# A change to a kernel

A Trainium2 kernel in raw Bass. Each change is traced through the code before it is run; then its result is given, and at the end why.

## The inputs

From the reference program:

~~~python
kernel_name = 'mk_vit_tower_cls_d1_tok_img2048_r4_435e9f'
~~~

The reference program's inputs, by name, type and shape:

~~~text
x: float32 [8, 256, 64, 2]
cls_tok: float32 [1, 1, 512]
L0_tok_log_dt: float32 [256]
L0_tok_B_ri: float32 [256, 64, 2]
L0_tok_inv_A_real: float32 [256, 64]
L0_tok_A_imag: float32 [256, 64]
L0_attn_Wq: float32 [512, 512]
L0_attn_bq: float32 [512]
L0_attn_Wk: float32 [512, 512]
L0_attn_bk: float32 [512]
L0_attn_Wv: float32 [512, 512]
L0_attn_bv: float32 [512]
L0_attn_Wo: float32 [512, 512]
L0_attn_bo: float32 [512]
L0_attn_spiral_weight: float32 [16]
L0_attn_helix_rotation: float32 [512]
L0_ffn_router_w: float32 [512, 8]
L0_ffn_router_b: float32 [8]
L0_ffn_expert_w: float32 [8, 512, 512]
L0_ffn_expert_b: float32 [8, 512]
L0_ffn_out_w: float32 [512, 512]
L0_ffn_out_b: float32 [512]
~~~

## The kernel

This version passes the check below. Parts that the changes do not touch are left out, as marked.

~~~python
from contextlib import ExitStack
import concourse.bass as bass
from concourse import mybir
F32 = mybir.dt.float32
F32R = mybir.dt.float32r
ALU = mybir.AluOpType
ACT = mybir.ActivationFunctionType
AX_X = mybir.AxisListType.X
P = 128
BANK = 512
EPS = 1e-5
TWO_PI_HI = 6.28125
# ... lines 13 to 15 left out
def vit_tower_kernel(nc, x, cls_tok, log_dt, B_ri, inv_A_real, A_imag, Wq, bq, Wk, bk, Wv, bv, Wo, bo,
                     spiral, rot, router_w, router_b, expert_w, expert_b, out_w, out_b, out):
    NB, NH_SSM, NS, _ = x.shape
    D = Wq.shape[0]
    NHEAD = spiral.shape[0]
    DH = D // NHEAD
    NE = router_w.shape[1]
    KC = D // P
# ... lines 24 to 26 left out
    KEYS = BODY + 1
# ... lines 28 to 30 left out
    NBP = D // NA
# ... lines 32 to 36 left out
    TURNS = LOW_TURNS + 2 * PIECES
    TILES = NB * HALVES
    CLS = TILES
    HB = 16
    GROUP = NB // 2
    CHUNKS = HALVES * 2 * 2
    SEL = 2
    NT = TILES + 1
    Y_RING = 4
    USED = -(-SEL * NB * KEYS // P)
    COLS = NT * SEL
    SLOTS = (SEL * NB * KEYS + NE * (P - 1)) // P
# ... lines 49 to 57 stand in the diff
    FIRST_BANKS = (4, 5, 6, 7, 4, 5, 6, 7)
    UNITS = KC * HALVES
    assert S2 == P and NBP * NA == D and NB * NA == 64 and HALVES == 2 and DH == 32
    with ExitStack() as whole:
        def sb(scope, name, shape, dt=F32):
            return scope.enter_context(nc.sbuf_tensor(name, shape, dt))
        def sem(name):
            return whole.enter_context(nc.semaphore(name))
        ps = whole.enter_context(nc.psum_tensor("ps", [P, 8, BANK], F32))
        ident = sb(whole, "ident", [P, P])
        with ExitStack() as in_routing:
            of_place = sb(in_routing, "of_place", [P, COLS, P], F32R)
            of_tile = sb(in_routing, "of_tile", [P, COLS, 2, SLOTS], F32R)
            chosen = sb(in_routing, "chosen", [P, PAD + COLS, NE])
            cum_a = sb(in_routing, "cum_a", [P, PAD + COLS, NE])
            cum_b = sb(in_routing, "cum_b", [P, PAD + COLS, NE])
        with ExitStack() as to_end:
            ow_hi = sb(to_end, "ow_hi", [P, KC, D], F32R)
            with ExitStack() as as_loaded:
                ow = sb(as_loaded, "ow", [P, KC, D])
            ow_lo = sb(to_end, "ow_lo", [P, KC, D], F32R)
            y_rows = sb(to_end, "y_rows", [P, Y_RING, SEL, D])
        with ExitStack() as in_startup:
            zs = sb(in_startup, "zs", [P, NZ, HALVES, 2, NS])
            zt = sb(in_startup, "zt", [P, NZ, HALVES, 2, NS])
            sb(in_startup, "unused", [P, D])
            w_pow = sb(in_startup, "w_pow", [P, HALVES, 2, NA, 2, NS])
            mask = sb(in_startup, "mask", [P, KC, P])
        tok = sb(whole, "tok", [P, TILES + 1, D])
# ... lines 87 to 93 left out
        before = sb(whole, "before", [P, P])
# ... lines 95 to 98 left out
        tile_of = sb(whole, "tile_of", [P, COLS])
# ... lines 100 to 106 left out
        def turned_matrix(name):
            high = sb(attn, f"{name}T_hi", [P, KC, D], F32R)
            with ExitStack() as as_loaded:
                raw = sb(as_loaded, f"{name}_raw", [P, KC, D])
            return raw, high, sb(attn, f"{name}T_lo", [P, KC, D], F32R)
# ... lines 112 to 122 left out
        u_sb = sb(attn, "u_sb", [P, D])
# ... lines 124 to 133 left out
        with ExitStack() as early:
# ... lines 135 to 144 left out
            cls_in = sb(early, "cls_in", [P, D])
            xhat_c = sb(early, "xhat_c", [P, D])
# ... lines 147 to 156 left out
        v_row = sb(mk, "v_row", [P, D])
        mk.close()
        slots = [ring[:, 0], ring[:, 1], r_low[:, :, :, :].rearrange("p (w m) s n -> p w m s n", w=2)]
# ... lines 160 to 169 left out
        xhat = sb(at, "xhat", [P, HALVES, D])
# ... lines 171 to 174 left out
        v_sb = sb(at, "v_sb", [P, HALVES, D])
        with ExitStack() as in_first_batch:
            vblk_hi = sb(in_first_batch, "vblk_hi", [P, KC, P], F32R)
            vblk_lo = sb(in_first_batch, "vblk_lo", [P, KC, P], F32R)
            bo_row = sb(in_first_batch, "bo_row", [1, D])
# ... lines 180 to 193 left out
        ones = sb(at, "ones", [P, HALVES, HPC])
        qblk_hi = sb(at, "qblk_hi", [P, KC, P], F32R)
        qblk_lo = sb(at, "qblk_lo", [P, KC, P], F32R)
        late = ExitStack()
        prb = sb(late, "prb", [P, 2, HPC, KPAD])
        pts = sb(late, "pts", [P, NHEAD, HALVES, KPAD])
        h_ob = sb(late, "h_ob", [P, HALVES, D])
        ob = sb(late, "ob", [P, D])
        late.close()
        oc_hi, oc_lo = qblk_hi, qblk_lo
        attn.close()
        ffn = whole
# ... lines 206 to 214 stand in the diff
            lgT = sb(in_front, "lgT", [P, 2, BANK])
        rows = sb(ffn, "rows", [P, 4, D])
        ew_hi = sb(ffn, "ew_hi", [P, NE, KC, D], F32R)
        with ExitStack() as in_front:
            xnT = sb(in_front, "xnT", [P, 2, KC, BANK])
        with ExitStack() as in_routing:
# ... lines 221 to 226 stand in the diff
        token_of = sb(ffn, "token_of", [P, SLOTS], mybir.dt.uint32)
        expert_of = sb(ffn, "expert_of", [P, SLOTS], mybir.dt.int32)
        stc = sb(ffn, "stc", [P, 6])
        mvc = sb(ffn, "mvc", [P, 2])
        rsc = sb(ffn, "rsc", [P, 2, HALVES])
        logits = sb(ffn, "logits", [P, NT, NE])
        top8 = sb(ffn, "top8", [P, NT, 8])
        idx8 = sb(ffn, "idx8", [P, NT, 8], mybir.dt.uint32)
        idxf = sb(ffn, "idxf", [P, NT, SEL])
        spread = sb(ffn, "spread", [P, 3, NT])
        row_count = sb(ffn, "row_count", [P, NE])
        tiles_to = sb(ffn, "tiles_to", [P, 2, 4 + NE])
        first_slot = sb(ffn, "first_slot", [P, NE])
        slotf = sb(ffn, "slotf", [P, COLS])
        slot_tile = sb(ffn, "slot_tile", [P, COLS])
        slot_place = sb(ffn, "slot_place", [P, COLS])
# ... lines 243 to 247 left out
        h_early = sb(ffn, "h_early", [P, EARLY_H, D])
        signals = {
            "pool_cls_zeroed": "the class tile's rows are zero",
            "pool_u_zeroed": "the class value's rows are zero",
            "pool_angle_step": "a step of the angles' chain",
            "pool_angles": "angles, then the scales and biases of q and k",
# ... lines 254 to 260 left out
            "pool_key_col": "four heads' probabilities of the class key, for a token tile",
# ... lines 262 to 265 left out
            "pool_out_bias": "a tile with the output bias added, to be kept for the end",
# ... lines 267 to 270 left out
            "act_cls_x": "high, then low part of the class row's column",
            "act_cls_value": "the class value's row, then high and low part of its column",
            "act_bias_high": "high part of v's bias, then its negative",
# ... lines 274 to 279 left out
            "act_tokens_kept": "token values of four channels, half of their rows",
            "act_xT_high": "high part of a turned tile",
            "act_qk_high": "high part of q or k of a chunk",
            "act_exp": "four heads' exponentials and their sums, for a token tile",
            "act_cls_exp": "the class query's",
            "act_pT_kept": "two heads' P^T of a token tile",
            "act_v_kept": "v of a tile",
            "act_oT_high": "high part of four heads' output",
            "act_xnT_kept": "a turned token tile of even number",
            "act_logitsT_kept": "logits of four tiles, experts on partitions",
            "act_places": "the slots' tiles times the tokens' places",
            "act_route_exp": "the exponentials of the gates",
            "act_expert_high": "high part of an expert's matrix",
            "act_slotT_high": "high part of a turned tile of slots",
            "act_gelu": "results of a tile of slots",
            "act_out_w_high": "high part of the output matrix",
# ... lines 296 to 301 left out
            "dve_r_upper": "two products of the table's upper half",
            "dve_l_product": "two products of coefficient and power, for a batch",
# ... lines 304 to 307 left out
            "dve_spread": "the class query spread over the heads, then the class rows' output",
            "dve_max": "two heads' maxima, for a token tile",
            "dve_recip": "four heads' reciprocal sums, for a token tile",
            "dve_normed": "four heads' probabilities, for a token tile",
            "dve_cls_max": "the class query's maxima",
            "dve_cls_step": "a step of the class query's probabilities",
            "dve_cls_pT": "the class query's probabilities, keys on partitions",
            "dve_key_probs": "the class key's probabilities, heads on partitions",
            "dve_oT_low": "low part of four heads' output",
            "dve_residual": "a tile after attention",
            "dve_attn_done": "the class rows after attention: all of it is done",
            "dve_stats2": "a step of the second norm's statistics",
            "dve_xn": "a token tile after the second norm",
            "dve_xnT_kept": "a turned token tile of odd number",
            "dve_route_step": "a step of the routing",
            "dve_logits": "logits of four tiles with the bias",
# ... lines 324 to 330 stand in the diff
            "dve_stores_used": "how many stores of slots hold a token's result",
            "dve_expert_low": "low part of an expert's matrix",
            "dve_slotT_low": "low part of a turned tile of slots",
            "dve_bias_added": "an expert's bias added",
            "dve_out_w_low": "low part of the output matrix",
            "dve_combined": "a step of gating and adding: two a tile",
            "dve_combT_low": "low part of a turned combined tile",
            "dve_out": "a finished tile",
            "pe_w_turned": "a chunk of a turned matrix of attention",
            "pe_w_rest": "such a chunk less its high part",
            "pe_cls_x": "the class row's column, then it less its high part",
            "pe_table_turned": "a bank of turned tables",
            "pe_tokens": "token values of four channels, half of their rows",
            "pe_x_turned": "a turned tile",
            "pe_qk": "q or k of a chunk",
            "pe_cls_value": "the class value's row, its column, then that less its high part",
            "pe_u": "the class value and biases through Wo",
            "pe_scores": "four heads' scores, for a token tile",
# ... lines 349 to 351 left out
            "pe_p_turned": "two heads' P^T of a token tile",
# ... lines 353 to 355 left out
            "pe_cls_projected": "the class rows through Wo",
            "pe_xn_turned": "a turned token tile",
            "pe_logitsT": "logits of four tiles, experts on partitions",
            "pe_logits": "a tile's logits",
            "pe_ranks": "entries in earlier rows, and in all rows",
            "pe_token_of": "tile and place of every slot's token",
            "pe_slot_turned": "a turned tile of slots",
            "pe_expert": "a tile of slots through its expert",
# ... lines 364 to 369 left out
            "loaded_vectors": "biases of q, k and v",
            "loaded_wq": "Wq",
            "loaded_wk": "Wk",
            "loaded_wv": "Wv",
            "loaded_wo": "Wo",
            "loaded_bo": "bo",
            "loaded_cls": "the class token",
            "loaded_cls_row": "the class token, for its norm",
            "loaded_tokens0": "the first batch's tokens",
            "loaded_near": "the tokens of the rest of the first channels",
            "loaded_far": "the tokens of the other channels",
# ... lines 381 to 387 stand in the diff
        }
        s = {name: sem(name) for name in signals}
        st_h = [sem(f"stored_h{i}") for i in range(2)]
# ... lines 391 to 399 stand in the diff
        xn_dram = nc.dram_tensor("xn_dram", [NT * P, D], F32).ap()
        y_slots = nc.dram_tensor("y_slots", [(SLOTS + SEL) * P, D], F32).ap()
        def store_rows(engine, n, q):
            first, at = (n // 2 - 2) * GROUP * NA, q * 32 + n % 2 * HB
            engine.dma_start(tok1_dram[first:first + GROUP * NA, at:at + HB, :],
                             so[q * 32:(q + 1) * 32, n % 2, :].rearrange("r (h b) -> r h b", h=HB)).then_inc(s_row[n % 2], 16)
        def of_end(t):
            return h_early[:, t, :] if t < EARLY_H else h_late[:, t - EARLY_H, :]
        def tiles_in_pairs(engine, step):
            step(0, 0, True)
            step(1, 1, True)
# ... lines 411 to 413 left out
            step(NT - 1, 0, False)
# ... lines 415 to 417 left out
        def _(sp):
            whole.enter_context(nc.allow_non_contiguous_dma(reason="a few hundred words of parameters"))
            sp.dma_start(cls_in[0:NB, :], cls_tok[0, :, :].broadcast_to([NB, D])).then_inc(s["loaded_cls_row"], 16)
# ... lines 421 to 438 left out
            for i in range(USED, SLOTS):
                sp.dma_start(y_slots[i * P:(i + 1) * P, :], u_sb[:, :]).then_inc(ld_ew[NE - 1], 16)
# ... lines 441 to 456 left out
            for n in range(4):
                sp.wait_ge(s["act_tokens_kept"], n + 1)
                sp.dma_start(tok0_dram[:, n * HB:(n + 1) * HB, :], so[:, n % 2, :].rearrange("r (h b) -> r h b", h=HB)
                             ).then_inc(s_row[n % 2], 16)
            for row in s_row:
# ... lines 462 to 465 left out
            for g in range(2, 4):
# ... lines 467 to 470 left out
                for row in s_row:
# ... lines 472 to 475 left out
            sp.dma_start(ob[:, :], out_b.rearrange("(a n) -> a n", a=1).broadcast_to([P, D])
                         ).then_inc(s["loaded_out_bias"], 16)
            sp.wait_ge(s["pool_cls_zeroed"], 1)
            sp.dma_start(tok[0:NB, CLS, :], cls_tok[0, :, :].broadcast_to([NB, D])).then_inc(s["loaded_cls"], 16)
            def load_expert(e):
                sp.dma_start(ew[:, e, :, :], expert_w[e].rearrange("(k p) d -> p k d", p=P)
                             ).then_inc(ld_ew[e], 16)
            def keep_h(m, st):
                sp.wait_ge(s["pool_out_bias"], 2 * m + st + 1)
                sp.dma_start(h_dram[st * NB + m], h_ob[:, st, :]).then_inc(st_h[st], 16)
# ... lines 486 to 508 left out
                load_expert(e)
            keep_h(NB - 1, 1)
            for st in range(HALVES):
                keep_xn(NB - 1, st)
            sp.wait_ge(s["pool_out_bias"], NT)
            sp.dma_start(h_dram[CLS], h_ob[:, 0, :]).then_inc(st_h[0], 16)
            sp.wait_ge(s["dve_xn"], NT)
            sp.dma_start(xn_dram[CLS * P:, :], tok[:, CLS, :]).then_inc(s["stored_xn"], 16)
            sp.wait_ge(s["pe_logits"], NT)
            sp.wait_ge(st_h[0], 16 * (NB + 2))
            sp.wait_ge(st_h[1], 16 * (NB + 1))
            sp.dma_start(eb[:, :, :].rearrange("p e d -> p (e d)"),
# ... lines 521 to 538 stand in the diff
                else:
                    sp.dma_start(out[:, 0, :], of_end(t)[0:NB]).then_inc(s["stored_out"], 16)
            for done in st_y:
                sp.wait_ge(done, 16 * SLOTS // 2)
            sp.wait_ge(s["stored_out"], (TILES + 1) * 16)
        @block.gpsimd
        def _(pool):
            pool.memset(u_sb[:, :], 0.0).then_inc(s["pool_u_zeroed"], 1)
            nc.gpsimd.memset(ident[:, :], 0.0).then_inc(s["pool_identity"], 1)
            pool.wait_ge(s["pool_identity"], 1)
            nc.gpsimd.affine_select(out=ident[:, :], in_=ident[:, :], compare_op=ALU.not_equal, fill=1.0, base=0,
                                    pattern=[[-1, P]], channel_multiplier=1).then_inc(s["pool_identity"], 1)
# ... lines 551 to 557 left out
            pool.iota(tile_of[:, :], pattern=[[1, NT], [0, SEL]], base=0, channel_multiplier=0,
# ... lines 559 to 572 left out
            pool.tensor_scalar(valid[:, 1:2], valid[:, 0:1], 1.0, None, ALU.subtract).then_inc(s["pool_routing_const"], 1)
# ... lines 574 to 596 left out
            link(pool.tensor_scalar(turns[:, :, :], turns[:, :, :], ROUND_MAGIC, None, ALU.subtract))
# ... lines 598 to 687 left out
            pool.wait_ge(s["pe_xn_turned"], NT)
            pool.wait_ge(s["stored_xn"], 16 * NT)
# ... lines 690 to 692 left out
            for i in range(SLOTS):
                if i >= 2:
                    pool.wait_ge(s["pe_slot_turned"], i - 1)
                pool.indirect_dma_start(
                    out=rows[:, i % 2, :], out_offset=None, in_=xn_dram,
                    in_offset=bass.IndirectOffsetOnAxis(ap=token_of[:, i:i + 1], axis=0)).then_inc(got_x[i % 2], 16)
            pool.wait_ge(s["dve_stores_used"], 1)
            stored = pool.value_load(stores_used[0:1, 0:1], min_val=8 * USED, max_val=8 * SLOTS)
# ... lines 701 to 703 left out
            for t in range(NT):
                if t >= Y_RING:
                    pool.wait_ge(s["dve_combined"], 2 * (t - Y_RING + 1))
                for k in range(SEL):
                    pool.indirect_dma_start(
                        out=y_rows[:, t % Y_RING, k, :], out_offset=None, in_=y_slots,
                        in_offset=bass.IndirectOffsetOnAxis(ap=slot_of[:, SEL * t + k:SEL * t + k + 1], axis=0)
                        ).then_inc(got_y[t % Y_RING], 16)
        @block.scalar
        def _(act):
# ... lines 714 to 719 left out
            act.activation(nident[:, :], ident[:, :], ACT.Copy, scale=-1.0).then_inc(s["act_neg_ident"], 1)
            class_column = ps[:, 4, 0:KC * NB].rearrange("p (k t) -> p k t", k=KC)[:, :, 0:2]
            def w_high(n, dst):
                for ic in range(KC):
                    act.wait_ge(s["pe_w_turned"], n * KC + ic + 1)
                    act.activation(dst[:, ic, :], ps[:, W_BANK[n] + ic, :], ACT.Copy).then_inc(s["act_w_high"], 1)
            def w_low(n, dst):
                for ic in range(KC):
                    act.wait_ge(s["pe_w_rest"], n * KC + ic + 1)
                    act.activation(dst[:, ic, :], ps[:, W_BANK[n] + ic, :], ACT.Copy).then_inc(s["act_w_low"], 1)
            def w_scale(raw, scale):
                for o in range(KC):
                    act.activation(raw[:, o, :], raw[:, o, :], ACT.Copy, scale=scale[:, o:o + 1]
# ... lines 733 to 737 left out
            act.activation(xc_hi[:, :, :], class_column, ACT.Copy).then_inc(s["act_cls_x"], 1)
            w_low(1, woT_lo)
            act.wait_ge(s["pe_cls_x"], 2)
            act.activation(xc_lo[:, :, :], class_column, ACT.Copy).then_inc(s["act_cls_x"], 1)
# ... lines 742 to 747 left out
            act.activation(v_row[0:2, :], ps[0:2, 7, :], ACT.Copy).then_inc(s["act_cls_value"], 1)
# ... lines 749 to 753 left out
            act.activation(bvc_hi[:, :], bv_col[:, :], ACT.Copy).then_inc(s["act_bias_high"], 1)
# ... lines 755 to 757 left out
            act.activation(bvc_neg[:, :], bvc_hi[:, :].bitcast(F32), ACT.Copy, scale=-1.0).then_inc(s["act_bias_high"], 1)
            value = ps[:, 5, 0:2 * KC].rearrange("p (k t) -> p k t", k=KC)
            def value_high():
                act.wait_ge(s["pe_cls_value"], 2)
                act.activation(vc_hi[:, :, :], value, ACT.Copy).then_inc(s["act_cls_value"], 1)
                act.wait_ge(s["pool_head_mask"], 1)
                act.wait_ge(s["act_cls_value"], 2)
                for ci in range(KC):
                    act.activation(vblk_hi[:, ci, :], mask[:, ci, :], ACT.Copy, scale=vc_hi[:, ci, 0:1].bitcast(F32)
                                   ).then_inc(s["act_vblk"], 1)
            def value_low():
                act.wait_ge(s["pe_cls_value"], 3)
                act.activation(vc_lo[:, :, :], value, ACT.Copy).then_inc(s["act_cls_value"], 1)
                act.wait_ge(s["act_cls_value"], 3)
                for ci in range(KC):
                    act.activation(vblk_lo[:, ci, :], mask[:, ci, :], ACT.Copy, scale=vc_lo[:, ci, 0:1]
                                   ).then_inc(s["act_vblk"], 1)
            def value_bias():
                act.wait_ge(s["act_vblk"], 2 * KC)
                act.wait_ge(s["act_bias_high"], 2)
                act.activation(vblk_hi[:, :, NHEAD:NHEAD + 1], bvc_hi[:, :].bitcast(F32).unsqueeze(2), ACT.Copy
# ... lines 779 to 782 left out
            def keep_u():
                for k in range(SEL):
                    act.wait_ge(st_h[k], 16)
                act.wait_ge(ld_ew[NE - 1], 16 * (SLOTS - USED))
                act.wait_ge(s["pe_u"], 1)
                act.activation(u_sb[0:32, :], ps[0:32, 5, :], ACT.Copy).then_inc(s["act_u"], 1)
            def turned(n, dst, col):
                act.wait_ge(s["pe_table_turned"], n + 1)
                act.activation(dst[:, :, col:col + 4], ps[:, n % 4, :].rearrange("p (q h) -> p h q", q=4),
                               ACT.Copy).then_inc(s["act_table_kept"], 1)
# ... lines 793 to 800 left out
            def keep_tokens(*chunks):
                for n in chunks:
                    g = n // 2
                    act.wait_ge(s["pe_tokens"], n + 1)
                    if n >= 2:
                        act.wait_ge(s_row[n % 2], 16 * (n // 2 if n < 6 else 6))
                    for k in range(2):
                        e = act.activation(so[:, n % 2, k * BANK:(k + 1) * BANK], ps[:, 4 + 2 * (n % 2) + k, :], ACT.Copy)
# ... lines 809 to 823 left out
            def hi_xT(n, bank, st):
                act.wait_ge(s["pe_x_turned"], n + 1)
                act.activation(xT_hi[:, :, st * P:st * P + P], ps[:, bank, :].rearrange("p (k t) -> p k t", k=KC),
                               ACT.Copy).then_inc(s["act_xT_high"], 1)
            act.activation(xT_hi[:, :, BODY:KPAD], xc_hi[:, :, :].bitcast(F32), ACT.Copy).then_inc(s["act_xT_high"], 1)
# ... lines 829 to 846 left out
            def keep_pt(c, u, b):
# ... lines 848 to 850 left out
                act.activation(pts[:, slot:slot + 2, :, st * P:(st + 1) * P],
                               ps[:, 4, :].rearrange("p (h t s) -> p h t s", h=2, t=HALVES),
                               ACT.Copy).then_inc(s["act_pT_kept"], 1)
            def keep_v(c, st):
                act.wait_ge(s["pe_values"], c * HALVES + st + 1)
                act.activation(v_sb[:, st, :], ps[:, 7, :], ACT.Copy).then_inc(s["act_v_kept"], 1)
            def hi_ot(c, gr):
                act.wait_ge(s["pe_pv"], c * KC + gr + 1)
                act.activation(oT_hi[:, gr, :], ps[:, 5, 0:BODY], ACT.Copy).then_inc(s["act_oT_high"], 1)
# ... lines 860 to 932 left out
            def hi_expert(e):
                act.wait_ge(ld_ew[e], ew_from[e] + 16)
                act.activation(ew_hi[:, e, :, :], ew[:, e, :, :], ACT.Copy).then_inc(s["act_expert_high"], 1)
# ... lines 936 to 946 left out
            def hi_turned(bank, u, done):
                act.activation(xnT_hi[:, u, :, :], ps[:, bank, :].rearrange("p (k t) -> p k t", k=KC), ACT.Copy
                               ).then_inc(s[done], 1)
            n = 0
            for q, tiles in enumerate(QUADS):
                for j in range(len(tiles)):
                    if j % 2 == 0:
# ... lines 954 to 956 left out
                        act.activation(xnT[:, q % 2, :, j * P:(j + 1) * P],
                                       ps[:, (n + j) % 4, :].rearrange("p (k t) -> p k t", k=KC), ACT.Copy
                                       ).then_inc(s["act_xnT_kept"], 1)
                n += len(tiles)
                act.wait_ge(s["pe_logitsT"], q + 1)
                if q >= 2:
                    act.wait_ge(s["pe_logits"], 4 * (q - 1))
                act.activation(lgT[:, q % 2, 0:len(tiles) * P], ps[:, 4 + q % 2, 0:len(tiles) * P], ACT.Copy
                               ).then_inc(s["act_logitsT_kept"], 1)
            for e in range(3, 5):
                hi_expert(e)
            act.wait_ge(s["dve_gate_gap"], 1)
            act.activation(spread[:, 1, :], spread[:, 0, :], ACT.Exp).then_inc(s["act_route_exp"], 1)
            for e in range(5, 7):
                hi_expert(e)
# ... lines 972 to 979 stand in the diff
                    act.wait_ge(s["pe_expert"], i - 1)
                hi_turned(4 + u % 2, u % 2, "act_slotT_high")
            def gelu(i, u, first):
                act.wait_ge(s["dve_bias_added"], i + 1)
                if not first:
                    act.wait_ge(st_y[u % 2], 8 * (i - u))
                act.activation(rows[:, 2 + u % 2, :], ps[:, u, :], ACT.Gelu_apprx_tanh).then_inc(s["act_gelu"], 1)
            def store_slots(i, u):
                act.wait_ge(s["act_gelu"], i + 1)
                act.dma_start(y_slots.rearrange("(i p) d -> i p d", p=P)[i], rows[:, 2 + u % 2, :]
                              ).then_inc(st_y[u % 2], 16)
            hi_xs(0, 0, True)
            hi_xs(1, 1, True)
            gelu(0, 0, True)
# ... lines 994 to 999 stand in the diff
                    store_slots(2 * k + u - 1, u + 1)
                    gelu(2 * k + u, u, False)
            hi_xs(SLOTS - 1, 1, False)
            store_slots(SLOTS - 3, 1)
            gelu(SLOTS - 2, 0, False)
            store_slots(SLOTS - 2, 0)
            gelu(SLOTS - 1, 1, False)
            store_slots(SLOTS - 1, 1)
            def keep_combT(t, u, first):
                act.wait_ge(s["pe_comb_turned"], t + 1)
                if first:
                    act.wait_ge(s["pe_expert"], SLOTS)
                else:
                    act.wait_ge(s["pe_out"], t - 1)
                act.activation(combT_hi[:, u, :, :], ps[:, 4 + u, :].rearrange("p (k t) -> p k t", k=KC), ACT.Copy
# ... lines 1015 to 1017 left out
        def _(dve):
# ... lines 1019 to 1044 left out
            link(dve.tensor_tensor(t1, t1, t0, ALU.subtract))
# ... lines 1046 to 1051 left out
            dve.tensor_scalar(xhat_c[0:NB, :], cls_in[0:NB, :], cmv[0:NB, 0:1], crs[0:NB, 1:2], ALU.subtract, ALU.mult
# ... lines 1053 to 1059 left out
            for k in range(8):
# ... lines 1061 to 1066 left out
                put(dve.tensor_tensor(after[:, :, 0, :], squares[:, :, 0, :], squares[:, :, 1, :], ALU.subtract))
# ... lines 1068 to 1081 left out
            def channel_powers():
# ... lines 1083 to 1092 left out
                link(dve.tensor_tensor(t0, t0, t1, ALU.subtract))
# ... lines 1094 to 1136 left out
            def piece(hf, p):
                if turned_before(hf, p):
                    dve.wait_ge(s["pe_table_turned"], turned_before(hf, p))
                to = slots[SLOT_OF[p]]
# ... lines 1141 to 1164 left out
            def ln(n, tiles, rows):
                for i, t in enumerate(tiles):
                    dve.bn_stats(lnst[0:rows, i, :], tok[0:rows, t, :]).then_inc(s["dve_ln_step"], 1)
                for i in range(2):
                    dve.wait_ge(s["dve_ln_step"], n * 5 + 2)
                    dve.bn_aggr(lnmv[0:rows, i, :], lnst[0:rows, i, :]).then_inc(s["dve_ln_step"], 1)
                dve.wait_ge(s["dve_ln_step"], n * 5 + 4)
                dve.tensor_scalar(lnr[0:rows, 0, :], lnmv[0:rows, :, 1], EPS, None, ALU.add).then_inc(s["dve_ln_step"], 1)
            def ln_apply(n, tiles, rows):
                dve.wait_ge(s["pool_step"], n + 1)
                for i, t in enumerate(tiles):
                    dve.tensor_scalar(xhat[0:rows, i, :], tok[0:rows, t, :], lnmv[0:rows, i, 0:1],
                                      lnr[0:rows, 1, i:i + 1], ALU.subtract, ALU.mult).then_inc(s["dve_xhat"], 1)
# ... lines 1178 to 1185 left out
            def lo_xT(n, bank, st):
                dve.wait_ge(s["act_xT_high"], n + 2)
                dve.tensor_tensor(xT_lo[:, :, st * P:st * P + P], ps[:, bank, :].rearrange("p (k t) -> p k t", k=KC),
                                  xT_hi[:, :, st * P:st * P + P].bitcast(F32), ALU.subtract).then_inc(s["dve_xT_low"], 1)
            lo_xT(0, 0, 0)
            lo_xT(1, 1, 1)
            def lo_qk(c, m, first=False):
# ... lines 1193 to 1195 left out
                dve.scalar_tensor_tensor(out=dst[:, ci, :], in0=ps[:, bank, 0:KPAD], scalar=bias[:, ci:ci + 1],
                                         in1=hi[:, ci, :].bitcast(F32), op0=ALU.add, op1=ALU.subtract
# ... lines 1198 to 1221 left out
            def lo_ot(c, gr):
                dve.wait_ge(s["act_oT_high"], c * KC + gr + 1)
                dve.tensor_tensor(oT_lo[:, gr, :], ps[:, 5, 0:BODY], oT_hi[:, gr, :].bitcast(F32), ALU.subtract)
# ... lines 1225 to 1236 left out
            def normalise(m, st):
# ... lines 1238 to 1240 left out
                dve.tensor_scalar(t, t, mv2[:, st, 0:1], rs2[:, 1, st:st + 1], ALU.subtract, ALU.mult
# ... lines 1242 to 1293 left out
            def after_norm(c, u, first, last):
# ... lines 1295 to 1299 left out
                if u == 1 and not last:
                    dve.wait_ge(s["pool_step"], c + 2)
                    for i in range(2):
                        dve.tensor_scalar(xhat[:, i, :], tok[:, i * NB + c + 1, :], lnmv[:, i, 0:1], lnr[:, 1, i:i + 1],
                                          ALU.subtract, ALU.mult).then_inc(s["dve_xhat"], 1)
# ... lines 1305 to 1368 left out
            dve.tensor_tensor(oc_lo[:, :, 0:NB], ocls[:, :, :], oc_hi[:, :, 0:NB].bitcast(F32), ALU.subtract
                              ).then_inc(s["dve_spread"], 1)
            def lo_expert(e):
                dve.wait_ge(s["act_expert_high"], e + 1)
                dve.tensor_tensor(ew_lo[:, e, :, :], ew[:, e, :, :], ew_hi[:, e, :, :].bitcast(F32), ALU.subtract
                                  ).then_inc(s["dve_expert_low"], 1)
            for e in range(2):
                lo_expert(e)
# ... lines 1377 to 1379 left out
            lo_expert(2)
# ... lines 1381 to 1398 left out
            dve.wait_ge(s["pool_out_bias"], NT)
            dve.tensor_scalar(tok[:, CLS, :], tok[:, CLS, :], mvc[:, 0:1], rsc[:, 1, 0:1], ALU.subtract, ALU.mult
                              ).then_inc(s["dve_xn"], 1)
            def lo_turned(bank, u, done):
                dve.tensor_tensor(xnT_lo[:, u, :, :], ps[:, bank, :].rearrange("p (k t) -> p k t", k=KC),
                                  xnT_hi[:, u, :, :].bitcast(F32), ALU.subtract).then_inc(s[done], 1)
            n_route = [0]
            def then(ins):
# ... lines 1407 to 1411 left out
            def top_two(q, tiles):
                n = 4 * q + len(tiles)
# ... lines 1414 to 1422 left out
                for t in tiles:
                    e = dve.max(top8[:, t, :], logits[:, t, :])
                then(e)
                for t in tiles:
                    e = dve.max_index(idx8[:, t, :], top8[:, t, :], logits[:, t, :])
                then(e)
# ... lines 1429 to 1431 left out
            for q, tiles in enumerate(QUADS):
                for j in range(len(tiles)):
# ... lines 1434 to 1440 left out
                n += len(tiles)
# ... lines 1442 to 1444 left out
            then(dve.tensor_copy(idxf[:, :, :], idx8[:, :, 0:SEL]))
            then(dve.tensor_scalar(idxf[:, CLS, :], idxf[:, CLS, :], valid[:, 0:1], valid[:, 1:2], ALU.mult, ALU.add))
            dve.wait_ge(s["pool_sums_cleared"], 4)
            picked = chosen[:, PAD:, :]
            then(dve.tensor_tensor(picked, bc(iota_e[:, :].unsqueeze(1), [P, COLS, NE]),
                                   bc(idxf[:, :, :].rearrange("p t k -> p (t k)").unsqueeze(2), [P, COLS, NE]),
# ... lines 1451 to 1453 left out
            dve.tensor_tensor(spread[:, 0, :], top8[:, :, 1], top8[:, :, 0], ALU.subtract).then_inc(s["dve_gate_gap"], 1)
            level, a, b = 1, chosen, cum_a
            while level < COLS:
                then(dve.tensor_tensor(b[:, PAD:, :], a[:, PAD:, :], a[:, PAD - level:PAD - level + COLS, :], ALU.add))
                level, a, b = 2 * level, b, (cum_b if b is cum_a else cum_a)
            dve.wait_ge(s["pe_ranks"], 1)
            then(dve.tensor_scalar(tiles_to[:, 0, 4:], ps[:, 1, 0:NE], P / 2 - 0.5, 1.0 / P, ALU.add, ALU.mult))
            then(dve.tensor_scalar(tiles_to[:, 0, 4:], tiles_to[:, 0, 4:], ROUND_MAGIC, ROUND_MAGIC, ALU.add, ALU.subtract))
            for i, level in enumerate((1, 2, 4)):
                x, y = tiles_to[:, i % 2, :], tiles_to[:, (i + 1) % 2, :]
                then(dve.tensor_tensor(y[:, 4:], x[:, 4:], x[:, 4 - level:4 - level + NE], ALU.add))
            then(dve.scalar_tensor_tensor(out=first_slot[:, :], in0=tiles_to[:, 1, 3:3 + NE], scalar=float(P),
                                          in1=ps[:, 0, 0:NE], op0=ALU.mult, op1=ALU.add))
            z = b[:, PAD:, :]
            then(dve.tensor_tensor(z, a[:, PAD:, :], bc(first_slot[:, :].unsqueeze(1), [P, COLS, NE]), ALU.add))
            then(dve.tensor_tensor(z, z, picked, ALU.mult))
            then(dve.tensor_reduce(slotf[:, :], z, AX_X, ALU.add))
            then(dve.tensor_tensor(slotf[:, COLS - SEL:], slotf[:, COLS - SEL:], spare[:, :], ALU.add))
            then(dve.tensor_scalar(slot_tile[:, :], slotf[:, :], -P / 2 - 0.5, 1.0 / P, ALU.add, ALU.mult))
            then(dve.tensor_scalar(slot_tile[:, :], slot_tile[:, :], ROUND_MAGIC, ROUND_MAGIC, ALU.add, ALU.subtract))
            dve.tensor_tensor(hit[:, :, :], bc(iota_i[:, :].unsqueeze(1), [P, COLS, SLOTS]),
                              bc(slot_tile[:, :].unsqueeze(2), [P, COLS, SLOTS]), ALU.is_equal).then_inc(s["dve_hit"], 1)
            then(dve.scalar_tensor_tensor(out=slot_place[:, :], in0=slot_tile[:, :], scalar=-float(P), in1=slotf[:, :],
                                          op0=ALU.mult, op1=ALU.add))
# ... lines 1478 to 1484 stand in the diff
            then(dve.tensor_scalar(slot_of[:, :], slotf[:, :], -1.0, None, ALU.add))
            then(dve.tensor_tensor(reached[:, :, :], bc(iota_i[:, :].unsqueeze(2), [P, SLOTS, NE - 1]),
                                   bc(tiles_to[:, 1, 4:4 + NE - 1].unsqueeze(1), [P, SLOTS, NE - 1]), ALU.is_ge))
            then(dve.tensor_reduce(tile_expert[:, :], reached[:, :, :], AX_X, ALU.add))
            dve.tensor_copy(expert_of[:, :], tile_expert[:, :]).then_inc(s["dve_expert_of"], 1)
# ... lines 1490 to 1495 stand in the diff
                                     in1=ps[:, 2, SLOTS:2 * SLOTS], op0=ALU.mult, op1=ALU.add
                                     ).then_inc(s["dve_token_of"], 1)
            dve.wait_ge(s["act_route_exp"], 1)
# ... lines 1499 to 1505 stand in the diff
                lo_turned(4 + u % 2, u % 2, "dve_slotT_low")
            def add_bias(i, u):
                e = dve.value_load(expert_of[0:1, bass.ds(i, 1)], min_val=0, max_val=NE - 1)
                dve.wait_ge(s["pe_expert"], i + 1)
                dve.tensor_tensor(ps[:, u, :], ps[:, u, :], eb[:, e, :], ALU.add).then_inc(s["dve_bias_added"], 1)
# ... lines 1511 to 1523 stand in the diff
                for u in range(2):
# ... lines 1525 to 1530 stand in the diff
                dve.wait_ge(s["act_combT_high"], t + 1)
                dve.tensor_tensor(combT_lo[:, u, :, :], ps[:, 4 + u, :].rearrange("p (k t) -> p k t", k=KC),
                                  combT_hi[:, u, :, :].bitcast(F32), ALU.subtract).then_inc(s["dve_combT_low"], 1)
# ... lines 1534 to 1540 stand in the diff
                                  ).then_inc(s["dve_combined"], 1)
                dve.wait_ge(s["dve_combined"], 2 * t + 1)
                dve.scalar_tensor_tensor(out=comb[:, u, :], in0=y_rows[:, t % Y_RING, 1, :], scalar=gates[:, t, 1:2],
                                         in1=comb[:, u, :], op0=ALU.mult, op1=ALU.add).then_inc(s["dve_combined"], 1)
                if not (first and u == 0):
                    lo_combT(t - 1, (u + 1) % 2)
# ... lines 1547 to 1558 stand in the diff
            residual_out(NT - 2, 1)
            residual_out(NT - 1, 0)
        @block.tensor
        def _(pe):
            pe.wait_ge(s["pool_identity"], 2)
            def w_turn(raw, n):
                for ic in range(KC):
                    if n >= 2:
                        pe.wait_ge(s["act_w_low"], (n - 2) * KC + ic + 1)
                    if n == 2 and ic == KC - 1:
                        pe.wait_ge(s["act_cls_value"], 1)
                    for o in range(KC):
# ... lines 1571 to 1592 left out
            def turn_pieces(hf, p0, p1):
                upper = PIECES - NB
                for p in range(p0, p1):
# ... lines 1596 to 1599 left out
                    of = slots[SLOT_OF[p]]
# ... lines 1601 to 1616 left out
            def tokens(*chunks):
# ... lines 1618 to 1683 left out
            tokens(4, 5)
            turn_pieces(1, PIECES - GROUP, PIECES)
            tokens(6)
# ... lines 1687 to 1693 left out
            tokens(7)
# ... lines 1695 to 1710 left out
            def scores(c, u):
# ... lines 1712 to 1714 left out
                for a, b in ((q_hi, k_hi), (q_lo, k_hi), (q_hi, k_lo)):
                    for j in range(HPC):
                        rows = slice(j * DH, (j + 1) * DH)
                        mm = pe.matmul(ps[:, j, 0:KPAD], a[rows, ci, st * P:(st + 1) * P], b[rows, ci, :],
# ... lines 1719 to 1890 left out
            def logits_of(q, tiles):
                n = 4 * q + len(tiles)
# ... lines 1893 to 1896 left out
                w = len(tiles) * P
# ... lines 1898 to 1901 left out
            def sum_chunks(q, tiles):
# ... lines 1903 to 1905 left out
                for j, t in enumerate(tiles):
# ... lines 1907 to 1912 left out
            for q, tiles in enumerate(QUADS):
                for t in tiles:
# ... lines 1915 to 1917 left out
                            pe.wait_ge(s["act_xnT_kept"], n // 2 - 1)
                        else:
                            pe.wait_ge(s["dve_xnT_kept"], n // 2 - 1)
                    turn(tok[:, t], n % 4).then_inc(s["pe_xn_turned"], 1)
                    n += 1
                if q >= 1:
                    sum_chunks(q - 1, QUADS[q - 1])
                logits_of(q, tiles)
            sum_chunks(len(QUADS) - 1, QUADS[-1])
            pe.wait_ge(s["dve_row_count"], 1)
            pe.matmul(ps[:, 0, 0:NE], before[:, :], row_count[:, :], start=True, stop=True)
# ... lines 1929 to 1936 stand in the diff
            def turn_xs(i, u):
                pe.wait_ge(got_x[u % 2], 8 * (i - u % 2) + 16)
                turn(rows[:, u % 2], 4 + u % 2).then_inc(s["pe_slot_turned"], 1)
            def expert(i, u, first):
                e = pe.value_load(expert_of[0:1, bass.ds(i, 1)], min_val=0, max_val=NE - 1)
                if first:
                    pe.wait_ge(s["dve_expert_low"], e + 1)
                elif not isinstance(i, int) and u == 0:
                    pe.wait_ge(s["dve_expert_low"], NE)
                pe.wait_ge(s["dve_slotT_low"], i + 1)
                if not first:
                    pe.wait_ge(s["act_gelu"], i - 1)
                for k in range(KC):
                    mm = split3(ps[:, u, :], (xnT_hi[:, u, k, :], xnT_lo[:, u, k, :]),
                                (ew_hi[:, e, k, :], ew_lo[:, e, k, :]), k == 0, k == KC - 1)
                mm.then_inc(s["pe_expert"], 1)
# ... lines 1953 to 1965 left out
            def project_out(t, u):
                pe.wait_ge(s["dve_combT_low"], t + 1)
                for k in range(KC):
                    mm = split3(ps[:, 6 + u, :], (combT_hi[:, u, k, :], combT_lo[:, u, k, :]),
                                (ow_hi[:, k, :], ow_lo[:, k, :]), k == 0, k == KC - 1)
                mm.then_inc(s["pe_out"], 1)
            def back(t, u, first):
                pe.wait_ge(s["dve_combined"], 2 * t + 2)
                turn(comb[:, u], 4 + u).then_inc(s["pe_comb_turned"], 1)
                if not (first and u == 0):
                    project_out(t - 1, (u + 1) % 2)
            pe.wait_ge(s["dve_out_w_low"], 1)
            tiles_in_pairs(pe, back)
            pe.wait_ge(s["dve_out"], NT - 2)
            project_out(NT - 1, 0)
# ... lines 1981 to 2003 left out
~~~

## The check

Each version is built for the chip and then run in the instruction-level simulator with its race detector on. The run must end, and the outputs must be finite and agree with the reference within bounds. A version can fail by a data race, a semaphore race, a deadlock, NaN or inf, wrong values, a read of memory that it has not written, or a refusal by the build. The simulator fills memory that was never written with NaN and refuses most reads of bytes that still belong to an earlier tile.

## Change 1, to the kernel above

~~~diff
--- before.py
+++ after.py
@@ -49,9 +49,8 @@
     LOOPED = NT // 2
     PAD = 1 << (COLS - 1).bit_length() - 1
     EARLY_H = 2
-    SPLIT = 24
+    SPLITS = (0, 8, 16, 24)
     LOWS_IN_ATTENTION = 3
-    LOWS_IN_ROUTING = 5
     QUADS = [[2 * q, NB + 2 * q, 2 * q + 1, NB + 2 * q + 1] for q in range(NB // 2)] + [[CLS]]
     assert SLOTS % 4 == 0 and NT % 2 == 1
     W_BANK = (4, 0, 4, 0)
@@ -206,9 +205,6 @@
         with ExitStack() as as_loaded:
             ew = sb(as_loaded, "ew", [P, NE, KC, D])
         with ExitStack() as at_end:
-            combT_hi = sb(at_end, "combT_hi", [P, 2, KC, P], F32R)
-            combT_lo = sb(at_end, "combT_lo", [P, 2, KC, P], F32R)
-            comb = sb(at_end, "comb", [P, 2, D])
             h_late = sb(at_end, "h_late", [P, NT - EARLY_H, D])
         ew_lo = sb(ffn, "ew_lo", [P, NE, KC, D], F32R)
         with ExitStack() as in_front:
@@ -221,6 +217,7 @@
             hit = sb(in_routing, "hit", [P, COLS, SLOTS])
         xnT_hi = sb(ffn, "xnT_hi", [P, 2, KC, P], F32R)
         xnT_lo = sb(ffn, "xnT_lo", [P, 2, KC, P], F32R)
+        combT_hi, combT_lo, comb = xnT_hi, xnT_lo, rows[:, 0:2]
         eb = sb(ffn, "eb", [P, NE, D])
         gates = sb(ffn, "gates", [P, NT, SEL])
         slot_of = sb(ffn, "slot_of", [P, COLS], mybir.dt.uint32)
@@ -324,7 +321,7 @@
             "dve_row_count": "a row's number of entries for each expert",
             "dve_gate_gap": "second logits less first ones",
             "dve_hit": "the slots' tiles, one-hot",
-            "dve_onehot": "the slots' tiles times the tokens' tiles, then two pieces of the slots' places, one-hot",
+            "dve_onehot": "the slots' tiles times the tokens' tiles, then pieces of the slots' places, one-hot",
             "dve_token_of": "the token of every slot",
             "dve_expert_of": "the expert of every tile of slots",
             "dve_gates": "the gates",
@@ -381,7 +378,7 @@
             "loaded_router": "the router",
             "loaded_out_bias": "the output bias",
             "loaded_biases": "the experts' biases",
-            "loaded_h": "the first token tiles, back for the end",
+            "loaded_h": "token tiles, back for the end",
             "stored_xn": "normed token tiles",
             "loaded_out_w": "the output matrix",
             "stored_out": "finished rows",
@@ -391,9 +388,9 @@
         got_x = [sem(f"got_x{i}") for i in range(2)]
         st_y = [sem(f"st_y{i}") for i in range(2)]
         got_y = [sem(f"got_y{i}") for i in range(Y_RING)]
-        ld_ew = [sem(f"loaded_expert{e}_or_tile") for e in range(NE)]
-        s_row = ld_ew[Y_RING:Y_RING + 2]
-        ew_from = [0] * Y_RING + [16 * 10] * 2 + [0, 16 * (SLOTS - USED)]
+        ld_ew = [sem(f"loaded_expert{e}") for e in range(NE)]
+        s_row = ld_ew[4:6]
+        ew_from = [0] * 4 + [16 * 10] * 2 + [0, 16 * (SLOTS - USED)]
         tok0_dram = nc.dram_tensor("tok0_dram", [P, P // 2, NBP], F32).ap()
         tok1_dram = nc.dram_tensor("tok1_dram", [NB * NA, P, NBP], F32).ap()
         h_dram = nc.dram_tensor("h_dram", [NT, P, D], F32).ap()
@@ -521,18 +518,14 @@
                          expert_b.rearrange("e d -> (e d)").rearrange("(a n) -> a n", a=1).broadcast_to([P, NE * D])
                          ).then_inc(s["loaded_biases"], 16)
             sp.wait_ge(s["dve_token_of"], 1)
+            sp.wait_ge(s["pe_slot_turned"], 3)
             sp.dma_start(ow[:, :, :], out_w.rearrange("(k p) d -> p k d", p=P)).then_inc(s["loaded_out_w"], 16)
-            for t in range(EARLY_H):
-                sp.dma_start(h_early[:, t, :], h_dram[t]).then_inc(s["loaded_h"], 16)
-            sp.wait_ge(s["pe_expert"], SLOTS)
-            def load_h(t):
-                sp.dma_start(h_late[:, t - EARLY_H, :], h_dram[t]).then_inc(ld_ew[(t - EARLY_H) % Y_RING], 16)
-            for t in range(EARLY_H, EARLY_H + Y_RING):
-                load_h(t)
+            sp.wait_ge(s["dve_expert_low"], NE)
+            for t in range(NT):
+                sp.wait_ge(s["pe_expert"], t + 2)
+                sp.dma_start(of_end(t), h_dram[t]).then_inc(s["loaded_h"], 16)
             for t in range(TILES + 1):
                 sp.wait_ge(s["dve_out"], t + 1)
-                if EARLY_H <= t < NT - Y_RING:
-                    load_h(t + Y_RING)
                 if t < TILES:
                     st = t // NB
                     sp.dma_start(out[t % NB, 1 + st * P:1 + st * P + P, :], of_end(t)).then_inc(s["stored_out"], 16)
@@ -972,8 +965,6 @@
             act.wait_ge(s["dve_hit"], 1)
             act.activation(of_tile[:, :, 1, :], hit[:, :, :], ACT.Copy, scale=part[:, 0:1]).then_inc(s["act_places"], 1)
             hi_expert(NE - 1)
-            act.wait_ge(s["loaded_out_w"], 16)
-            act.activation(ow_hi[:, :, :], ow[:, :, :], ACT.Copy).then_inc(s["act_out_w_high"], 1)
             def hi_xs(i, u, first):
                 act.wait_ge(s["pe_slot_turned"], i + 1)
                 if not first:
@@ -994,6 +985,8 @@
             hi_xs(2, 0, False)
             store_slots(0, 0)
             gelu(1, 1, True)
+            act.wait_ge(s["loaded_out_w"], 16)
+            act.activation(ow_hi[:, :, :], ow[:, :, :], ACT.Copy).then_inc(s["act_out_w_high"], 1)
             with act.Fori(1, SLOTS // 2 - 1) as k:
                 for u in range(2):
                     hi_xs(2 * k + u + 1, u + 1, False)
@@ -1478,7 +1471,7 @@
             dve.wait_ge(s["dve_hit"], 1)
             dve.tensor_tensor(of_tile[:, :, 0, :], hit[:, :, :], bc(tile_of[:, :].unsqueeze(2), [P, COLS, SLOTS]),
                               ALU.mult).then_inc(s["dve_onehot"], 1)
-            for c0, c1 in ((0, SPLIT), (SPLIT, COLS)):
+            for c0, c1 in zip(SPLITS, SPLITS[1:] + (COLS,)):
                 shape = [P, c1 - c0, P]
                 dve.tensor_tensor(of_place[:, c0:c1, :], bc(iota_p[:, :].unsqueeze(1), shape),
                                   bc(slot_place[:, c0:c1].unsqueeze(2), shape), ALU.is_equal).then_inc(s["dve_onehot"], 1)
@@ -1490,6 +1483,7 @@
             then(dve.tensor_scalar(pairs_used[:, 0:1], tiles_to[:, 1, 3 + NE:4 + NE], 0.5, 0.25, ALU.mult, ALU.add))
             then(dve.tensor_scalar(pairs_used[:, 1:2], pairs_used[:, 0:1], ROUND_MAGIC, ROUND_MAGIC, ALU.add, ALU.subtract))
             dve.tensor_scalar(stores_used[:, :], pairs_used[:, 1:2], 16.0, None, ALU.mult).then_inc(s["dve_stores_used"], 1)
+            lo_expert(LOWS_IN_ATTENTION)
             dve.wait_ge(s["pe_token_of"], 1)
             then(dve.tensor_copy(token_tile[:, :], ps[:, 2, 0:SLOTS]))
             dve.scalar_tensor_tensor(out=token_of[:, :], in0=token_tile[:, :], scalar=float(P),
@@ -1499,7 +1493,7 @@
             then(dve.tensor_scalar(spread[:, 2, :], spread[:, 1, :], 1.0, None, ALU.add))
             then(dve.reciprocal(gates[:, :, 0], spread[:, 2, :]))
             dve.tensor_tensor(gates[:, :, 1], gates[:, :, 0], spread[:, 1, :], ALU.mult).then_inc(s["dve_gates"], 1)
-            for e in range(LOWS_IN_ATTENTION, LOWS_IN_ROUTING):
+            for e in range(LOWS_IN_ATTENTION + 1, NE - 1):
                 lo_expert(e)
             def lo_xs(i, u):
                 dve.wait_ge(s["act_slotT_high"], i + 1)
@@ -1511,13 +1505,9 @@
             dve.wait_ge(s["dve_expert_of"], 1)
             lo_xs(0, 0)
             lo_xs(1, 1)
-            for e in range(LOWS_IN_ROUTING, NE):
-                lo_expert(e)
+            lo_expert(NE - 1)
             dve.wait_ge(s["loaded_biases"], 16)
             add_bias(0, 0)
-            dve.wait_ge(s["act_out_w_high"], 1)
-            dve.tensor_tensor(ow_lo[:, :, :], ow[:, :, :], ow_hi[:, :, :].bitcast(F32), ALU.subtract
-                              ).then_inc(s["dve_out_w_low"], 1)
             lo_xs(2, 0)
             add_bias(1, 1)
             with dve.Fori(1, SLOTS // 2 - 1) as k:
@@ -1525,6 +1515,9 @@
                     lo_xs(2 * k + u + 1, u + 1)
                     add_bias(2 * k + u, u)
             lo_xs(SLOTS - 1, 1)
+            dve.wait_ge(s["act_out_w_high"], 1)
+            dve.tensor_tensor(ow_lo[:, :, :], ow[:, :, :], ow_hi[:, :, :].bitcast(F32), ALU.subtract
+                              ).then_inc(s["dve_out_w_low"], 1)
             add_bias(SLOTS - 2, 0)
             add_bias(SLOTS - 1, 1)
             def lo_combT(t, u):
@@ -1534,7 +1527,7 @@
             def combine(t, u, first):
                 dve.wait_ge(got_y[t % Y_RING], 32 * (t // Y_RING + 1))
                 if first:
-                    dve.wait_ge(s["pe_expert"], SLOTS)
+                    dve.wait_ge(s["pe_slot_turned"], SLOTS)
                 else:
                     dve.wait_ge(s["pe_comb_turned"], t - 1)
                 dve.tensor_scalar(comb[:, u, :], y_rows[:, t % Y_RING, 0, :], gates[:, t, 0:1], None, ALU.mult
@@ -1547,12 +1540,10 @@
                 if not first:
                     residual_out(t - 2, u)
             def residual_out(t, u):
-                if t >= EARLY_H:
-                    dve.wait_ge(ld_ew[(t - EARLY_H) % Y_RING], 16 * ((t - EARLY_H) // Y_RING + 2))
                 dve.wait_ge(s["pe_out"], t + 1)
                 dve.tensor_tensor(of_end(t), ps[:, 6 + u, :], of_end(t), ALU.add).then_inc(s["dve_out"], 1)
             dve.wait_ge(s["dve_gates"], 1)
-            dve.wait_ge(s["loaded_h"], 16 * EARLY_H)
+            dve.wait_ge(s["loaded_h"], 16 * NT)
             for t in range(NT):
                 combine(t, t % 2, t < 2)
             lo_combT(NT - 1, 0)
@@ -1929,8 +1920,8 @@
             pe.matmul(ps[:, 1, 0:NE], all_one[:, :], row_count[:, :], start=True, stop=True).then_inc(s["pe_ranks"], 1)
             pe.wait_ge(s["act_places"], 1)
             for c in range(COLS):
-                if c in (0, SPLIT):
-                    pe.wait_ge(s["dve_onehot"], 2 if c == 0 else 3)
+                if c in SPLITS:
+                    pe.wait_ge(s["dve_onehot"], 2 + SPLITS.index(c))
                 mm = pe.matmul(ps[:, 2, 0:2 * SLOTS], of_place[:, c, :], of_tile[:, c, :, :],
                                start=(c == 0), stop=(c == COLS - 1))
             mm.then_inc(s["pe_token_of"], 1)
~~~

### Trace

1. The hunks, in order.
 - `SPLIT` becomes `SPLITS = (0, 8, 16, 24)`, and `LOWS_IN_ROUTING` goes.
 - `combT_hi`, `combT_lo` and `comb` leave `at_end` and become `xnT_hi`, `xnT_lo` and `rows[:, 0:2]`. `h_late` moves to the base of `at_end`.
 - Signal texts change; `ld_ew` is renamed and no longer used for tiles.
 - SP: `ow` waits for `pe_slot_turned` 3. Token tiles load after `dve_expert_low` NE and `pe_expert` t+2, all on `loaded_h`.
 - ACT: `ow_hi` moves behind `gelu(1, 1, True)`.
 - DVE: four one-hot pieces; `lo_expert` calls and `ow_lo` move; `combine` waits for `pe_slot_turned`; `loaded_h` must reach 16*NT.
 - PE: waits for `dve_onehot` by `SPLITS.index(c)`.

2. Sizes. `NB * NA == 64`, and SP's four chunks of HB = 16 fill the 64 of `P // 2`. The old `SPLIT` of 24 lay inside COLS, which fits NB = 8: TILES 16, NT 17, COLS 34. `ew_from` has eight entries, so NE = 8. The banks of 512 and `v_row[0:2, :]` kept from a whole bank give D = 512 and KC = 4. With KEYS = 257 (the line for BODY is left out), entries are 2*8*257 = 4112, USED is 33 and SLOTS is (4112 + 8*127)//128 = 40.

3. One-hot pieces. `zip(SPLITS, SPLITS[1:] + (COLS,))` gives (0,8), (8,16), (16,24), (24,34). `dve_onehot` is 1 after `of_tile`, then 2, 3, 4, 5. PE at c = 0, 8, 16, 24 waits for 2, 3, 4, 5. The counts match piece by piece.

4. `comb` over `rows[:, 0:2]`. Does a combine overwrite a gathered slot tile that PE still reads? `pe.wait_ge(got_x[u % 2], ...)` stands before each turn, and `dve.wait_ge(s["pe_slot_turned"], SLOTS)` covers all 40 turns, hence all gathers. GELU uses rows 2 and 3. `rows` is allocated before the alias line. Later writes wait for `pe_comb_turned` t-1. This closes.

5. `combT_*` over `xnT_*`. Same shape [P, 2, KC, P] and F32R. ACT's first two copies wait for `pe_expert` SLOTS, so every expert matmul has read `xnT_hi` and `xnT_lo`. DVE writes `combT_lo` only after `act_combT_high`. Banks 4 and 5: PE has waited for `dve_slotT_low` of every tile before `back`, and that follows ACT's read as well. Closed by those waits.

6. Output matrix. `ow` waits for `pe_slot_turned` 3; ACT waits for `loaded_out_w` after `hi_xs(2, 0, False)`, which already needed the third turn, so no cycle arises there. The routing buffers under `ow` and `ow_hi` were last read by the token matmuls, before `dve_token_of`. DVE forms `ow_lo` after its loop, and PE waits for `dve_out_w_low` only after the experts. ACT's copy stands before its loop and needs nothing from DVE's later lines. No cycle.

7. Expert low parts. `lo_expert(3)` needs `act_expert_high` 4, from ACT's `range(3, 5)`, which precedes its wait for `dve_gate_gap`. Then 4 to 6: ACT makes 5 and 6 after `act_route_exp`. Then 7, made before `hi_xs`. The count on `dve_expert_low` stays in order of e and reaches 8 before `add_bias(0, 0)`.

8. The token tile loads. Which bytes is `h_late` on? `ew` is taken in `as_loaded`, which closes; `h_late` is taken in `at_end`, which closes; then `ew_lo = sb(ffn, "ew_lo", ...)` is taken. All three start at one address. The same pattern puts `ow_lo` over `ow`, where the subtraction runs in place. So `h_late` lies on `ew_lo`, and the wait for `dve_expert_low` NE protects only `ew`, not the low parts PE still reads.

9. Bytes. An expert's low part is 4*512*4 = 8192 bytes a partition; a token tile is 2048. `of_end(t)` for t >= 2 uses index t-2, so tiles 2 to 5 cover expert 0, 6 to 9 expert 1, 10 to 13 expert 2, and 14 to 16 most of expert 3. Before the change, every `h_late` load followed `pe_expert` SLOTS, and that wait is the one removed.

10. Does `pe_expert` t+2 replace it? Slots are laid out by expert: `first_slot` is 128 times the exclusive running sum of tiles, so expert 0's tiles come first. Tile 2 loads at `pe_expert` 4, when slot tiles 0 to 3 are done. That is safe only if expert 0 has at most 4 tiles. Tile 6 (count 8) needs experts 0 and 1 within 8; tile 10 (12) needs three within 12; tile 14 (16) needs four within 16.

11. The counts. 4112 entries over 8 experts average 514, which rounds up to 5 tiles of 128. At that load slot tile 4 reads `ew_lo[:, 0, k, :]` while SP's load writes `ew_lo`'s first 2048 bytes. By tile 14, experts 0 to 3 would hold about 18 to 20 tiles against 16. The rounding makes all four bounds hold only if the first four experts are lightly loaded throughout. The drawn counts are not printed.

12. Is there any other order between that load and PE's reads? SP waits for `pe_expert` and `dve_expert_low` only; PE's `expert` waits for `dve_expert_low`, `dve_slotT_low` and `act_gelu`, none tied to `loaded_h`. The matmul of tile i and the DMA released at t+2 <= i are unordered. The Trainium skill's page on the architecture says engines run in parallel and synchronise only through semaphores.

13. The wait for `loaded_h` 16*NT takes the full total of 17 loads, so partial increments do no harm, and SP reaches every load without needing `dve_out`. No deadlock.

14. Weighing. The aliases of `comb` and `combT`, the pieces and the moved output matrix close. The open place is `h_late` over `ew_lo`: a load released by a slot-tile count, while the expert living in those bytes may have more tiles. With a mean above 4 tiles an expert, an unordered write against PE's reads is the likely first failure, reported as a data race; only favourable routing counts avoid it.

Verdict before the run: it fails with a data race (chance of passing: 17 in 100).

### Result

The version failed with a data race.

~~~text
RaceCondition: Single-core race (core 0)
WRITE(h_late) without proper synchronization with prior op READ(ew_lo) which is PE instruction #4104, but this WRITE is only synchronized with PE instructions through #4097. The current op is SDMA packets on HWDGE queue of SP (qSPDynamicHW) engines 0,1,2,3,4,5,6,7,8,9,10,11,12,13,14,15 (#113 on engine 0).
Prior Instruction I-6187 :  PE Matmult out=[dt.float32@ps_set:[[4096, 128], [1, 512]]] in=[dt.float32r@ew_lo_set:R[PE_tmp_6185][[16384, 128], [1, 512]], dt.float32r@xnT_hi_set:[[1024, 128], [1, 128]]] start_tensor_calc=False stop_tensor_calc=False tile_size=(128, 128) tile_position=(0, 0) 
Current Instruction I-231 :  SP DMACopy wait:S[pe_expert]>=4 out=[dt.float32@h_late_set:[[7680, 128], [1, 512]]] in=[dt.float32@h_dram_set+131072:[[512, 128], [1, 512]]] queue=qSPDynamicHW mode=Copy oob_is_err=True cce_op=AluOpType.bypass single_packet=False ant_dge_precooked=True  update:S[loaded_h]+=16
~~~

## Trying a fix

Steps 8 to 12 found this. I-231 is SP's load of tile 2 (131072 = 2*128*512), waiting for `pe_expert` 4; PE #4104 still reads `ew_lo`, ordered only through #4097. Late tiles need dead bytes: `tok`, once turned and stored, permits the early loads.

~~~diff
--- before.py
+++ after.py
@@ -205,6 +205,5 @@
         with ExitStack() as as_loaded:
             ew = sb(as_loaded, "ew", [P, NE, KC, D])
-        with ExitStack() as at_end:
-            h_late = sb(at_end, "h_late", [P, NT - EARLY_H, D])
+        h_late = tok[:, EARLY_H:]
         ew_lo = sb(ffn, "ew_lo", [P, NE, KC, D], F32R)
         with ExitStack() as in_front:
~~~

`tok` has NT tiles, so 15 remain after EARLY_H. SP has waited for `pe_logits` NT, after every turn, and for `pe_slot_turned` 3, reached through gathers that followed `stored_xn` 16*NT. Thus readers of `tok` are finished, and no load touches `ew_lo`. No space is added and no count changes. The risk is a late use of `tok` in a left-out line, or another hidden fault; both seem unlikely. Chance of passing: 85 in 100.

The patched version failed with a data race.

~~~text
RaceCondition: Single-core race (core 0)
WRITE(y_rows) without proper synchronization with prior op WRITE(tok) that updates loaded_h to 144, but this WRITE only waited on loaded_h >= 0. Both are SDMA packets (numbered per (queue, engine) ring, over the whole run, in the order their producers registered them): prior is packets on HWDGE queue of SP (qSPDynamicHW) engines 0,1,2,3,4,5,6,7,8,9,10,11,12,13,14,15 (#119 on engine 0); current is packets on SWDGE queue 0 (qPoolDynamic) engines 0,1,2,3,4,5,6,7,8,9,10,11,12,13,14,15 (#40 on engine 0): different DMA queues, and nothing but a waited semaphore orders packets across queues. Remedy:  [cut]
[cut]
~~~

### A second try, on top of the first

The first try had the right fault, but its home was wrong. `in_startup` and its earlier siblings close before `tok` is taken, so `tok` lies over `ow_hi`, `ow`, `ow_lo` and `y_rows`: the last starts 2*8192 bytes in and ends at 32768 of 34816. `loaded_h` 144 is SP's ninth load, t = 8, into `tok`; Pool's current gather into `y_rows` has waited for none of it. The remedy text is cut. The two loads for t = 0 and 1 use `h_early` and can stay early. Tiles 2 to 16 need `ew_lo`'s bytes back, and slot counts t+2 cannot tell when an expert is done, so only `pe_expert` SLOTS orders them. The change's wait t+2 for late tiles started the original race; those alone are corrected.

~~~diff
--- before.py
+++ after.py
@@ -205,5 +205,6 @@
         with ExitStack() as as_loaded:
             ew = sb(as_loaded, "ew", [P, NE, KC, D])
-        h_late = tok[:, EARLY_H:]
+        with ExitStack() as at_end:
+            h_late = sb(at_end, "h_late", [P, NT - EARLY_H, D])
         ew_lo = sb(ffn, "ew_lo", [P, NE, KC, D], F32R)
         with ExitStack() as in_front:
@@ -522,5 +523,5 @@
             sp.wait_ge(s["dve_expert_low"], NE)
             for t in range(NT):
-                sp.wait_ge(s["pe_expert"], t + 2)
+                sp.wait_ge(s["pe_expert"], t + 2 if t < EARLY_H else SLOTS)
                 sp.dma_start(of_end(t), h_dram[t]).then_inc(s["loaded_h"], 16)
             for t in range(TILES + 1):
~~~

`h_late` returns to 30720 bytes inside `ew_lo`, written only after all SLOTS experts' matmuls; `dve_expert_low` NE covers `ew`. `tok` gets no late write, so `y_rows` is free again. SP waits on nothing that needs `loaded_h`, and DVE still waits for the full 16*NT, so no cycle or partial count arises. Neither run reached the end, so the aliased `comb` and `combT_*` could still hide a fault, though their traced waits close. Chance of passing: 87 in 100.

The patched version passed the check.

The patched version passed the check; it was not run on a chip. The patch cures the race and keeps the two early loads, but gives up overlapping the fifteen late ones with the experts. Since `dve.wait_ge(s["loaded_h"], 16 * NT)` stays, combining starts only after all of them. Corrections: "only `pe_expert` SLOTS orders them" is too strong, as `dve_bias_added` SLOTS would too. So would a smaller count of `pe_expert` that covers the worst routing: with KEYS = 257, experts 0 to 3, whose bytes `h_late` covers, fill at most (4112 + 4*127)//128 = 36 tiles. The counts t+2 are below any such bound. "SP waits on nothing that needs `loaded_h`" holds only up to the last load: `sp.wait_ge(s["dve_out"], t + 1)` needs it.

## Why change 1 failed

Before the change, `sp.wait_ge(s["pe_expert"], SLOTS)` stood before the first `load_h` and protected these bytes. `h_late` lay over `ew_lo` then too, 12288 bytes further in. `dve_expert_low` shows that the low parts are made, not that PE has finished reading them.

The first try brought its own fault. Buffers taken in sibling scopes that have closed share addresses with the next one taken, so a buffer whose own readers are done is free only if nothing laid over it is used while the new contents are needed. `ow_hi`, `ow_lo` and `y_rows` lie under `tok`.

That SP and PE are ordered only by semaphores is the rule of the Trainium skill's page on the architecture. A chip could therefore multiply by token values in place of weights; this was not run.

The trace in hindsight. The forecast was right. Steps 8 to 12 decided it: the shared address, the bound of four slot tiles for expert 0, and the missing order. The first message's partition step of 7680 is 15 * 512, so NT is 17 as in step 2, and 16384 is 8 * 4 * 512, so NE is 8.

Step 10 is incomplete on one point: `first_slot` also adds the entries in earlier rows, `in1=ps[:, 0, 0:NE]`; that the experts' tiles follow in order of expert stands. Step 2 assumed KEYS = 257, since the line for BODY is left out. Step 11 guessed at the routing counts; the race settles that PE still had `ew_lo` reads to make after count 4.

The patched version keeps the aliases of steps 4 and 5, the pieces of step 3, the moves of steps 6 and 7 and the full total of step 13, and it passes the check with them.

To carry over. When a load into memory shared with matrices still in use is moved earlier, check that its wait is ordered after the last read of those bytes. Where experts have a data-dependent number of tiles, a fixed tile count shows that only if it covers the most tiles that the experts in those bytes can have. Before moving the buffer elsewhere instead, check what else lies over the new bytes.
